# A change to a kernel

A Trainium2 kernel in Tile for eight cores. Each change is traced through the code before it is run; then its result is given, and at the end why.

## The inputs

From the reference program:

~~~python
kernel_name = 'mk_decoder_preln_d1_seqx_r8_5b6403'
~~~

The reference program's inputs, by name, type and shape, before any split over the cores:

~~~text
x: bfloat16 [32, 128, 128]
ctx_1024: bfloat16 [32, 77, 128]
L0_attn_Wq: bfloat16 [128, 128]
L0_attn_bq: bfloat16 [128]
L0_attn_Wk: bfloat16 [128, 128]
L0_attn_bk: bfloat16 [128]
L0_attn_Wv: bfloat16 [128, 128]
L0_attn_bv: bfloat16 [128]
L0_attn_Wp: bfloat16 [128, 128]
L0_attn_bp: bfloat16 [128]
L0_xattn_Wq: bfloat16 [128, 128]
L0_xattn_bq: bfloat16 [128]
L0_xattn_Wk: bfloat16 [128, 128]
L0_xattn_bk: bfloat16 [128]
L0_xattn_Wv: bfloat16 [128, 128]
L0_xattn_bv: bfloat16 [128]
L0_xattn_Wo: bfloat16 [128, 128]
L0_xattn_bo: bfloat16 [128]
L0_ffn_Wg: bfloat16 [128, 8]
L0_ffn_bg: bfloat16 [8]
L0_ffn_W1: bfloat16 [8, 128, 512]
L0_ffn_b1: bfloat16 [8, 512]
L0_ffn_W2: bfloat16 [8, 512, 128]
L0_ffn_b2: bfloat16 [8, 128]
L0_ffn_gamma: bfloat16 [128]
L0_ffn_beta: bfloat16 [128]
~~~

## The kernel

This version passes the check below.

~~~python
import numpy as np
import ml_dtypes
from contextlib import ExitStack
from concourse import bass, mybir
from concourse.libnrt import (
    PhysicalAddress,
    get_dma_mask_from_physical,
    logical_to_physical_core_id,
)
BF = mybir.dt.bfloat16
F32 = mybir.dt.float32
ACT = mybir.ActivationFunctionType
OP = mybir.AluOpType
AX = mybir.AxisListType
ET = mybir.EngineType
SHARD = ("core_a", "core_b", "hbm")
PSUM = bass.MemoryType.PSUM
NK = 77
VW = 56
SC = float(1.0 / np.sqrt(8.0))
def input_shard_spec():
    return {"x": (SHARD, None, None), "ctx_1024": (SHARD, None, None)}
def _consts():
    d = np.arange(128)
    inv = 1.0 / 10000.0 ** (np.arange(0, 8, 2, dtype=np.float32) / 8)
    fr = np.arange(128, dtype=np.float32)[None, :] * inv[(d % 8) // 2][:, None]
    cos = np.cos(fr)
    sin = np.sin(fr) * np.where(d % 2 == 0, -1.0, 1.0)[:, None]
    f32 = np.concatenate([cos, sin], axis=1).astype(np.float32)
    mask = np.zeros((128, 4, 128), np.float32)
    for j in range(4):
        mask[(d % 32) // 8 == j, j, :] = 1.0
    bf = np.concatenate([np.eye(128, dtype=np.float32), mask.reshape(128, 512)], axis=1)
    return f32, bf.astype(ml_dtypes.bfloat16)
def kernel(tc, ins, outs):
    nc = tc.nc
    out = outs[0]
    f32c, bfc = _consts()
    d_f32 = nc.inline_tensor(f32c, name="c_f32")
    d_bf = nc.inline_tensor(bfc, name="c_bf")
    P = lambda s: "L0_" + s
    with ExitStack() as ctx:
        cpool = ctx.enter_context(tc.tile_pool(name="const", bufs=1))
        wk = ctx.enter_context(tc.tile_pool(name="work", bufs=2))
        hp = ctx.enter_context(tc.tile_pool(name="hid", bufs=3))
        ps_s = ctx.enter_context(tc.tile_pool(name="ps_s", bufs=2, space=PSUM))
        ps_m = ctx.enter_context(tc.tile_pool(name="ps_m", bufs=3, space=PSUM))
        ps_w = ctx.enter_context(tc.tile_pool(name="ps_w", bufs=1, space=PSUM))
        ctx.enter_context(tc.manual_schedule())
        def ct(name, shape, dt=BF):
            return cpool.tile(shape, dt, name=name)
        def mps(shape, dt=F32):
            return ps_m.tile(shape, dt, name="mp", tag="mp")
        sp = nc.sync
        xb = ct("xb", [128, 4, 128])
        cb = ct("cb", [128, 640])
        cf = ct("cf", [128, 256], F32)
        ident = cb[:, 0:128]
        mask4 = cb[:, 128:640].rearrange("p (j t) -> p j t", j=4)
        cosT, sinT = cf[:, 0:128], cf[:, 128:256]
        ones = ct("ones", [128, 256])
        nc.vector.memset(ones[:], 1.0)
        nhalf = ct("nhalf", [128, 2], F32)
        nc.vector.memset(nhalf[:], -0.5)
        eps = ct("eps", [128, 1], F32)
        nc.vector.memset(eps[:], 1e-5)
        rows = ct("rows", [128, 10, 128])
        BQ, BK, BQS, BKS, BV, BP, CQ, CK, CV, CO = range(10)
        nc.gpsimd.memset(rows[:], 0.0)
        xv = ins["x"][:, :, :].rearrange("b t d -> t b d")
        sp.dma_start(out=xb[:, 0:2, :], in_=xv[:, 0:2, :])
        sp.dma_start(out=xb[:, 2:4, :], in_=xv[:, 2:4, :])
        sp.dma_start(out=cb[:], in_=d_bf[:, :])
        def loadw(name, key, eng=sp):
            t = ct(name, [128, 128])
            eng.dma_start(out=t[:], in_=ins[P(key)][:, :])
            return t
        def loadrow(i, key, eng=sp):
            eng.dma_start(out=rows[0:1, i, :], in_=ins[P(key)][None, :])
        wq = loadw("wq", "attn_Wq")
        wkk = loadw("wk", "attn_Wk")
        loadrow(BQ, "attn_bq")
        loadrow(BK, "attn_bk")
        sp.dma_start(out=cf[:], in_=d_f32[:, :])
        wv = loadw("wv", "attn_Wv")
        loadrow(BV, "attn_bv")
        cx = ct("cx", [NK, 4, 128])
        sp.dma_start(out=cx[:], in_=ins["ctx_1024"][:, :, :].rearrange("b k d -> k b d"))
        w2r = ct("w2r", [128, 4, 128])
        WK2, WV2, WQ2, WO2 = range(4)
        def loadx(i, key):
            sp.dma_start(out=w2r[:, i, :], in_=ins[P("xattn_" + key)][:, :])
        loadx(WK2, "Wk")
        loadx(WV2, "Wv")
        loadx(WQ2, "Wq")
        loadx(WO2, "Wo")
        loadrow(CK, "xattn_bk")
        loadrow(CV, "xattn_bv")
        wp = loadw("wp", "attn_Wp")
        loadrow(BP, "attn_bp")
        loadrow(CQ, "xattn_bq")
        loadrow(CO, "xattn_bo")
        xp = ct("xp", [128, 2, 2, 128])
        for p in range(2):
            sp.dma_start(
                out=xp[:, p],
                in_=ins["x"][2 * p : 2 * p + 2, :, :].flatten().rearrange("(t i d) -> t i d", i=2, d=128),
            )
        w1 = ct("w1", [128, 8, 512])
        wl = ct("wl", [128, 8, 512])
        wg = ct("wg", [128, 8])
        wgl = ct("wgl", [128, 8])
        w2 = ct("w2", [128, 8, 4, 128])
        b2 = ct("b2", [128, 2, 128])
        gam = ct("gam", [128, 128])
        bet = ct("bet", [128, 128])
        nc.gpsimd.memset(b2[:], 0.0)
        W1 = ins[P("ffn_W1")]
        sp.dma_start(out=wg[0:127, :], in_=ins[P("ffn_Wg")][0:127, :])
        sp.dma_start(out=wg[127:128, :], in_=ins[P("ffn_bg")][None, :])
        sp.dma_start(out=wgl[:], in_=ins[P("ffn_Wg")][127:128, :].to_broadcast([128, 8]))
        sp.dma_start(out=w1[0:127, :, :], in_=W1[:, 0:127, :].rearrange("e d h -> d e h"))
        sp.dma_start(out=w1[127:128, :, :], in_=ins[P("ffn_b1")][:, :].unsqueeze(0))
        sp.dma_start(
            out=wl[:], in_=W1[:, 127:128, :].rearrange("e o h -> o e h").to_broadcast([128, 8, 512])
        )
        sp.dma_start(
            out=w2[:], in_=ins[P("ffn_W2")][:, :, :].rearrange("e (c p) d -> p e c d", p=128)
        )
        for b in range(2):
            sp.dma_start(out=b2[8 * b : 8 * b + 8, b, :], in_=ins[P("ffn_b2")][:, :])
        sp.dma_start(out=gam[:], in_=ins[P("ffn_gamma")][None, :].to_broadcast([128, 128]))
        sp.dma_start(out=bet[:], in_=ins[P("ffn_beta")][None, :].to_broadcast([128, 128]))
        onesp = ct("onesp", [128, VW])
        nc.gpsimd.memset(onesp[:], 0.0)
        nc.gpsimd.memset(onesp[:, 24:32], 1.0)
        va = ct("va", [128, 4, 16, VW])
        vx = ct("vx", [NK, 4, 16, VW])
        for p in range(2):
            nc.vector.memset(va[:, 2 * p : 2 * p + 2], 0.0)
        xhb = [ct(f"xhb{p}", [128, 2, 128]) for p in range(2)]
        cbb = [ct(f"cbb{p}", [128, 128]) for p in range(2)]
        every = [ct(f"every{p}", [128, 8, 2, 128]) for p in range(2)]
        wsw = ct("wsw", [128, 2, 128])
        def swap(copy, dst, src):
            o = dst.rearrange("p (c s) -> p c s", s=2)
            v = src.rearrange("p (c s) -> p c s", s=2)
            copy(out=o[:, :, 0], in_=v[:, :, 1])
            copy(out=o[:, :, 1], in_=v[:, :, 0])
        def ln_moments(srcs, mv=None):
            n = len(srcs)
            st = wk.tile([128, n, 6], F32, name="st", tag=f"st{n}")
            if mv is None:
                mv = wk.tile([128, n, 2], F32, name="mv", tag=f"mv{n}", bufs=4)
            for i, src in enumerate(srcs):
                nc.vector.bn_stats(out=st[:, i, :], in_=src)
            for i in range(n):
                nc.vector.bn_aggr(out=mv[:, i, :], in_=st[:, i, :])
            return mv
        def ln_stats(srcs, into=None):
            n = len(srcs)
            mv = ln_moments(srcs, into and into[0])
            ve = wk.tile([128, n], F32, name="ve", tag=f"ve{n}")
            nc.vector.tensor_scalar(
                out=ve[:].unsqueeze(2), in0=mv[:, :, 1:2], scalar1=1e-5, scalar2=None, op0=OP.add
            )
            rs = into[1] if into else wk.tile([128, n], F32, name="rs", tag=f"rs{n}", bufs=4)
            nc.gpsimd.tensor_tensor(out=rs[:], in0=ve[:], in1=nhalf[:, 0:n], op=OP.pow)
            return mv, rs
        def ln_apply(dst, src, mv, rs, i=0):
            nc.vector.tensor_scalar(
                out=dst,
                in0=src,
                scalar1=mv[:, i, 0:1],
                scalar2=rs[:, i : i + 1],
                op0=OP.subtract,
                op1=OP.mult,
            )
        def turn(shape, dt=F32):
            return ps_w.tile(shape, dt, name="wps", tag="wps")
        wps = turn([128, 512])
        def warm(n, rhs=None):
            rhs = cb[:, 0:512] if rhs is None else rhs
            w = rhs.shape[-1]
            for _ in range(n):
                nc.tensor.matmul(wps[:, 512 - w : 512], ones[:, 0:128], rhs, start=True, stop=True)
        flat = lambda t: t.rearrange("p b t -> p (b t)")
        pself = [[ct(f"ps{b}{h}", [128, 8, 128]) for h in range(2)] for b in range(4)]
        pcross = [[ct(f"pc{b}{h}", [NK, 8, 128]) for h in range(2)] for b in range(4)]
        xhT = [ct(f"xhT{p}", [128, 2, 128]) for p in range(2)]
        comb = [ct(f"comb{p}", [128, 2, 8], F32) for p in range(2)]
        acc = [ct(f"acc{p}", [128, 2, 128], F32) for p in range(2)]
        xbt = [ct(f"xbt{p}", [128, 2, 128], F32) for p in range(2)]
        xh = [ct(f"xh{p}", [128, 2, 128], F32) for p in range(2)]
        q2m = [ct(f"q2m{b}", [128, 4, 128]) for b in range(4)]
        xn = [ct(f"xn{p}", [128, 2, 128]) for p in range(2)]
        xt = [ct(f"xt{p}", [128, 2, 128]) for p in range(2)]
        n2 = [ct(f"n2{b}", [128, 128]) for b in range(4)]
        t2 = [ct(f"t2{b}", [128, 128]) for b in range(4)]
        qk = ct("qk", [128, 2, 512])
        qm = ct("qm", [128, 4, 4, 128])
        def ln1(p):
            src = [xb[:, 2 * p + b, :] for b in range(2)]
            mv = ln_moments(src)
            lv = wk.tile([128, 2], F32, name="lv", tag="lv")
            nc.scalar.activation(out=lv[:].unsqueeze(2), in_=mv[:, :, 1:2], func=ACT.Ln, bias=eps[:])
            rs = wk.tile([128, 2], F32, name="rs", tag="rs2", bufs=4)
            nc.scalar.activation(out=rs[:], in_=lv[:], func=ACT.Exp, scale=-0.5)
            sts1[p] = src, mv, rs
        def ln1_apply(p):
            src, mv, rs = sts1[p]
            for b in range(2):
                ln_apply(xn[p][:, b, :], src[b], mv, rs, b)
        def tr1(p):
            pt = mps([128, 2, 128], BF)
            for b in range(2):
                nc.tensor.transpose(pt[:, b, :], xn[p][:, b, :], ident)
            nc.scalar.copy(out=xt[p][:], in_=pt[:])
        def proj(p):
            if p == 0:
                pq = ps_s.tile([128, 4, 256], F32, name="pq", tag="s")
                qs = [pq[:, i, :] for i in range(4)]
                halves = [pq[:, 0:2, :], pq[:, 2:4, :]]
            else:
                halves = [mps([128, 2, 256]) for _ in range(2)]
                qs = [h[:, i, :] for h in halves for i in range(2)]
            for i, (w, r) in enumerate(
                ((wq[:], BQ), (wkk[:], BK), (wsw[:, 0, :], BQS), (wsw[:, 1, :], BKS))
            ):
                nc.tensor.matmul(qs[i], rows[:, r, :], ones[:], start=True, stop=False)
                nc.tensor.matmul(qs[i], w, flat(xt[p][:]), start=False, stop=True)
            return halves
        def rope(p, pq, bs):
            n = len(bs)
            sl = slice(128 * bs[0], 128 * bs[-1] + 128)
            ta = wk.tile([128, 2, n, 128], BF, name="ta", tag=f"ta{n}")
            tb = wk.tile([128, 2, n, 128], BF, name="tb", tag=f"tb{n}")
            for t, i, cs in ((ta, 0, cosT), (tb, 1, sinT)):
                nc.vector.tensor_tensor(
                    out=t[:],
                    in0=pq[i][:, :, sl].rearrange("p i (b t) -> p i b t", b=n),
                    in1=cs.unsqueeze(1).unsqueeze(1).to_broadcast([128, 2, n, 128]),
                    op=OP.mult,
                )
            nc.vector.tensor_tensor(
                out=qk[:, :, 256 * p + sl.start : 256 * p + sl.stop], in0=ta[:].rearrange("p i b t -> p i (b t)"),
                in1=tb[:].rearrange("p i b t -> p i (b t)"), op=OP.add,
            )
            for b in bs:
                nc.vector.tensor_tensor(
                    out=qm[:, 2 * p + b],
                    in0=qk[:, 0:1, 256 * p + 128 * b : 256 * p + 128 * b + 128].to_broadcast([128, 4, 128]),
                    in1=mask4,
                    op=OP.mult,
                )
        def vself(p):
            pv = mps([128, 2, 128])
            for b in range(2):
                nc.tensor.matmul(pv[:, b, :], ones[:, 0:128], rows[:, BV, :], start=True, stop=False)
                nc.tensor.matmul(pv[:, b, :], xt[p][:, b, :], wv[:], start=False, stop=True)
            for b in range(2):
                nc.scalar.copy(out=va[:, 2 * p + b, :, 24:32], in_=pv[:, b, :].rearrange("p (h d) -> p h d", d=8))
        stile = {}
        def smm(i, hf):
            b = i % 4
            if i < 4:
                n, keys, q = 128, qk[:, 1, 128 * b : 128 * b + 128], qm[:, b]
            else:
                n, keys, q = NK, kx[:, b, :], q2m[b][:]
            s = ps_s.tile([128, 2, 512], F32, name="s", tag="s")
            for gg in range(2):
                g = 2 * hf + gg
                nc.tensor.matmul(
                    s[0:n, gg, :],
                    keys[32 * g : 32 * g + 32, :],
                    q[32 * g : 32 * g + 32, :, :].rearrange("p j t -> p (j t)"),
                    start=True,
                    stop=True,
                )
            stile[i, hf] = (s, n)
        def sexp(i, hf):
            s, n = stile.pop((i, hf))
            nc.scalar.activation(
                out=(pself if i < 4 else pcross)[i % 4][hf][:].rearrange("p h t -> p (h t)"),
                in_=s[0:n].rearrange("p a t -> p (a t)"),
                func=ACT.Exp,
                scale=SC,
            )
        def values(po, n, probs, vals):
            for j in range(4):
                for g in range(4):
                    h = 4 * g + j
                    lo = 24 - 8 * j
                    nc.tensor.matmul(
                        po[32 * g : 32 * g + 32, :],
                        onesp[0:n, lo : lo + 32] if vals is None else vals[:, h, lo : lo + 32],
                        probs[h // 8][:, h % 8, :],
                        start=j == 0,
                        stop=j == 3,
                    )
        ots = ct("ots", [128, 4, 128])
        otc = ct("otc", [128, 4, 128])
        sts = [None] * 8
        sts1 = {}
        po = {}
        def fill(ap, n):
            w = ap.shape[-1]
            for _ in range(n):
                nc.tensor.matmul(ap, ones[:, 0:128], cb[:, 0:w], start=True, stop=True)
        def dens(i):
            if i not in po:
                po[i] = mps([128, 2, 128])
            values(po[i][:, 1], 128 if i < 4 else NK, (pself if i < 4 else pcross)[i % 4], None)
        def vals(i):
            b = i % 4
            pv[i] = po[i][:, 0] if i < 7 else mps([128, 128])[:]
            if i < 4:
                values(pv[i], 128, pself[b], va[:, b])
            else:
                values(pv[i], NK, pcross[b], vx[:, b])
        LIM = 1e17
        low = ct("low", [128, 2, 8], F32)
        high = ct("high", [128, 2, 8], F32)
        nc.gpsimd.memset(low[:, 1], 1.0 / LIM)
        nc.gpsimd.memset(high[:, 0], LIM)
        def norm_ln(i):
            lds[i] = wk.tile([128, 128], F32, name="ld", tag="ld")
            nc.scalar.activation(out=lds[i][:], in_=po[i][:, 1], func=ACT.Ln)
        def norm_exp(i):
            rcs[i] = wk.tile([128, 128], F32, name="rc", tag="rc")
            nc.scalar.activation(out=rcs[i][:], in_=lds.pop(i)[:], func=ACT.Exp, scale=-1.0)
        def norm_mul(i):
            ot = ots if i < 4 else otc
            nc.vector.tensor_tensor(out=ot[:, i % 4, :], in0=pv.pop(i), in1=rcs.pop(i)[:], op=OP.mult)
        def spans(i):
            o = po.pop(i) if i < 7 else po[i]
            nc.vector.tensor_reduce(out=low[:, 0, i : i + 1], in_=o[:, 1], axis=AX.X, op=OP.max)
            nc.vector.tensor_reduce(out=high[:, 1, i : i + 1], in_=o[:, 1], axis=AX.X, op=OP.min)
        def x1(i):
            if i not in xps:
                xps[i] = mps([128, 128])
            x = xps[i]
            nc.tensor.matmul(x[:], ident, xb[:, i, :], start=True, stop=False)
            nc.tensor.matmul(x[:], ones[:, 0:128], rows[:, BP, :], start=False, stop=False)
            nc.tensor.matmul(x[:], ots[:, i, :], wp[:], start=False, stop=True)
            sts[i] = ln_stats([x[:]])
        def x2a(p):
            x = xps[4 + p] = wps[:, 256 * p : 256 * p + 256].rearrange("t (i d) -> t i d", i=2)
            for k, bias in enumerate((BP, CO)):
                nc.tensor.matmul(
                    x, ones[:, 0:128], rows[:, bias : bias + 1, :].to_broadcast([128, 2, 128]),
                    start=k == 0, stop=False,
                )
            for i in range(2):
                nc.tensor.matmul(x[:, i, :], ident, xp[:, p, i, :], start=False, stop=False)
                nc.tensor.matmul(
                    x[:, i, :], flat(ots[:, 2 * p : 2 * p + 2])[:, i::2], wp[:], start=False, stop=False
                )
        def x2b(p):
            for i in range(2):
                nc.tensor.matmul(
                    xps[4 + p][:, i, :],
                    flat(otc[:, 2 * p : 2 * p + 2])[:, i::2],
                    w2t[:, WO2, :],
                    start=False,
                    stop=i == 1,
                )
        def x2_stats(p, again=False):
            x = xps[4 + p]
            sts[4 + p] = ln_stats([x[:, i, :] for i in range(2)], sts[4 + p] if again else None)
        def tr2(i):
            pts[i] = mps([128, 128], BF)
            nc.tensor.transpose(pts[i][:], n2[i][:], ident)
        def ap3(p):
            for i in range(2):
                ln_apply(xhb[p][:, i, 0:127], xps[4 + p][:, i, 0:127], *sts[4 + p], i)
        def tr3(p):
            if p == 0:
                pts[4] = ups[0, 1][:, 0, 0:128].bitcast(BF).rearrange("p (i t) -> p i t", i=2)
            else:
                pts[5] = mps([128, 2, 128], BF)[:]
            for i in range(2):
                nc.tensor.transpose(pts[4 + p][:, i, :], xhb[p][:, i, :], ident)
        def evac2(i):
            nc.scalar.copy(out=t2[i][:], in_=pts.pop(i)[:])
        def evac3(p):
            (nc.scalar.copy if p == 0 else nc.vector.tensor_copy)(out=xhT[p][:], in_=pts.pop(4 + p))
        def rest(p):
            for i in range(2):
                ln_apply(xh[p][:, i, :], xps[4 + p][:, i, :], *sts[4 + p], i)
        def rest2(p):
            x = xps[4 + p]
            nc.vector.tensor_tensor(
                out=xbt[p][:], in0=x, in1=bet[:].unsqueeze(1).to_broadcast([128, 2, 128]), op=OP.add
            )
        lds = {}
        pv = {}
        rcs = {}
        xps = {}
        pts = {}
        pqs = {}
        def q2(i):
            pqs[i] = mps([128, 1, 128])
            nc.tensor.matmul(pqs[i][:, 0, :], rows[:, CQ, :], ones[:, 0:128], start=True, stop=False)
            nc.tensor.matmul(pqs[i][:, 0, :], w2t[:, WQ2, :], t2[i][:], start=False, stop=True)
        def mask2(i):
            nc.vector.tensor_tensor(
                out=q2m[i][:], in0=pqs.pop(i)[:].to_broadcast([128, 4, 128]), in1=mask4, op=OP.mult
            )
        gts = {}
        def gate_c(p):
            pl = mps([128, 2, 8])
            for b in range(2):
                nc.tensor.matmul(pl[:, b, :], xhT[p][:, b, :], wg[:], start=True, stop=True)
            lg = wk.tile([128, 2, 8], F32, name="lg", tag="lg")
            nc.vector.tensor_copy(out=lg[:], in_=pl[:])
            mx = wk.tile([128, 2, 8], F32, name="mx", tag="mx")
            for b in range(2):
                nc.vector.max(out=mx[:, b, :], in_=lg[:, b, :])
            lc = wk.tile([128, 2, 8], F32, name="lc", tag="lc")
            sel = wk.tile([128, 2, 8], F32, name="sel", tag="sel")
            sm = wk.tile([128, 2, 1], F32, name="sm", tag="sm")
            nc.vector.tensor_tensor(out=sm[:], in0=mx[:, :, 0:1], in1=mx[:, :, 1:2], op=OP.add)
            nc.vector.tensor_tensor(
                out=sel[:], in0=lg[:], in1=mx[:, :, 1:2].to_broadcast([128, 2, 8]), op=OP.is_ge
            )
            nc.vector.scalar_tensor_tensor(
                out=lc[:], in0=sm[:].to_broadcast([128, 2, 8]), scalar=-0.5, in1=lg[:], op0=OP.mult, op1=OP.add
            )
            gts[p] = lc, sel
        def gate_t(p):
            lc, sel = gts.pop(p)
            th = wk.tile([128, 2, 8], F32, name="th", tag="th")
            nc.scalar.activation(out=th[:], in_=lc[:], func=ACT.Tanh)
            nc.vector.scalar_tensor_tensor(
                out=th[:], in0=th[:], scalar=1.0, in1=sel[:], op0=OP.add, op1=OP.mult
            )
            nc.vector.tensor_scalar(out=comb[p][:], in0=th[:], scalar1=0.5, scalar2=None, op0=OP.mult)
            nc.vector.tensor_copy(
                out=cbb[p][:, 0:16], in_=comb[p][:].rearrange("p b e -> p (b e)")
            )
        def gate_b(p):
            pt = mps([128, 128], BF)
            nc.tensor.transpose(pt[:], cbb[p][:], ident)
            cT = wk.tile([128, 128], BF, name="cT", tag="cT")
            nc.vector.tensor_copy(out=cT[:], in_=pt[:])
            gts[p] = cT
        def gate_d(p):
            cT = gts.pop(p)
            pb = mps([128, 2, 128])
            nc.tensor.matmul(flat(pb[:]), cT[:], flat(b2[:]), start=True, stop=True)
            nc.vector.tensor_tensor(out=acc[p][:], in0=pb[:], in1=acc[p][:], op=OP.add)
        hts = {}
        ups = {}
        pys = {}
        def up_mm(p, e, between=None):
            if (p, e) not in ups:
                ups[p, e] = ps_s.tile([128, 4, 256], F32, name="hs", tag="s")
            s = ups[p, e]
            for c in range(4):
                nc.tensor.matmul(
                    s[:, c, :], w1[:, e, c * 128 : (c + 1) * 128], flat(xhT[p][:]), start=True, stop=True
                )
                if c == 0 and between:
                    between()
        def up_act(p, e):
            s = ups.pop((p, e))
            hts[p, e] = hp.tile([128, 4, 256], BF, name="hT", tag="hT")
            nc.scalar.activation(
                out=hts[p, e][:].rearrange("p c t -> p (c t)"),
                in_=s[:].rearrange("p c t -> p (c t)"),
                func=ACT.Gelu,
            )
        def up(p, e):
            up_mm(p, e)
            up_act(p, e)
        def up_halves(e):
            up_mm(1, e)
            s = ups.pop((1, e))
            for b in range(2):
                hts[1, e, b] = hp.tile([128, 4, 128], BF, name="hTh", tag=f"hTh{b}", bufs=1)
                nc.scalar.activation(out=hts[1, e, b][:], in_=s[:, :, 128 * b : 128 * b + 128], func=ACT.Gelu)
        def down_half(e, b):
            whole = hts.get((1, e))
            hT = hts[1, e, b][:] if whole is None else whole[:, :, 128 * b : 128 * b + 128]
            if (e, b) == (5, 1):
                py = turn([128, 128])
            elif (e, b) == (6, 0):
                py = ps_s.tile([128, 128], F32, name="pyl", tag="s")
            else:
                py = mps([128, 128])
            for c in range(4):
                nc.tensor.matmul(py[:], hT[:, c, :], w2[:, e, c, :], start=c == 0, stop=c == 3)
            nc.vector.scalar_tensor_tensor(
                out=acc[1][:, b, :], in0=py[:], scalar=comb[1][:, b, e : e + 1], in1=acc[1][:, b, :],
                op0=OP.mult, op1=OP.add,
            )
        def up_parts(p, e):
            hts[p, e] = hp.tile([128, 4, 256], BF, name="hT", tag="hT")
            ss = []
            for c in range(4):
                if c % 2 == 0:
                    ss.append(mps([128, 2, 256]))
                nc.tensor.matmul(
                    ss[-1][:, c % 2, :], w1[:, e, c * 128 : (c + 1) * 128], flat(xhT[p][:]), start=True, stop=True
                )
            for k, s in enumerate(ss):
                nc.scalar.activation(out=hts[p, e][:, 2 * k : 2 * k + 2, :], in_=s[:], func=ACT.Gelu)
        def last():
            for e in (5, 6, 7):
                for b in range(2):
                    down_half(e, b)
            mv = ln_moments([acc[1][:, b, :] for b in range(2)])
            lv = wk.tile([128, 2], F32, name="lv", tag="lv")
            rs = wk.tile([128, 2], F32, name="rs", tag="rs2", bufs=4)
            for b in range(2):
                nc.scalar.activation(out=lv[:, b : b + 1], in_=mv[:, b, 1:2], func=ACT.Ln, bias=eps[:])
            for b in range(2):
                nc.scalar.activation(out=rs[:, b : b + 1], in_=lv[:, b : b + 1], func=ACT.Exp, scale=-0.5)
            z = wk.tile([128, 2, 128], F32, name="z", tag="z")
            for b in range(2):
                nc.vector.scalar_tensor_tensor(
                    out=z[:, b, :], in0=acc[1][:, b, :], scalar=mv[:, b, 0:1], in1=gam[:],
                    op0=OP.subtract, op1=OP.mult,
                )
            for b in range(2):
                nc.vector.scalar_tensor_tensor(
                    out=mine[1][:, b, :], in0=z[:, b, :], scalar=rs[:, b : b + 1], in1=xbt[1][:, b, :],
                    op0=OP.mult, op1=OP.add,
                )
        def down(p, e):
            hT = hts.pop((p, e))
            py = mps([128, 2, 128])
            for b in range(2):
                for c in range(4):
                    nc.tensor.matmul(
                        py[:, b, :],
                        hT[:, c, 128 * b : 128 * b + 128],
                        w2[:, e, c, :],
                        start=c == 0,
                        stop=c == 3,
                    )
            pys[p, e] = py
        def addto(p, e):
            py = pys.pop((p, e))
            for b in range(2):
                nc.vector.scalar_tensor_tensor(
                    out=acc[p][:, b, :],
                    in0=py[:, b, :],
                    scalar=comb[p][:, b, e : e + 1],
                    in1=(xh if e == 0 else acc)[p][:, b, :],
                    op0=OP.mult,
                    op1=OP.add,
                )
        mine = [ct(f"mine{p}", [128, 2, 128]) for p in range(2)]
        def finish(p):
            mv, rs = ln_stats([acc[p][:, b, :] for b in range(2)])
            z = wk.tile([128, 2, 128], F32, name="z", tag="z")
            for b in range(2):
                nc.gpsimd.tensor_scalar(
                    out=z[:, b, :], in0=acc[p][:, b, :], scalar1=mv[:, b, 0:1], scalar2=rs[:, b : b + 1],
                    op0=OP.subtract, op1=OP.mult,
                )
            nc.gpsimd.tensor_tensor(
                out=z[:], in0=z[:], in1=gam[:].unsqueeze(1).to_broadcast([128, 2, 128]), op=OP.mult
            )
            nc.gpsimd.tensor_tensor(out=mine[p][:], in0=z[:], in1=xbt[p][:], op=OP.add)
        def send(p, cc):
            ev = every[p][:]
            for arm in tc.SwitchCoreId([ET.Pool]):
                rank = arm.logical % 8
                node = arm.node_id_4
                base = arm.logical - rank
                phys = [logical_to_physical_core_id(base + r, node, trn_type="TRN2") for r in range(8)]
                if rank == 0:
                    n = sum(bin(get_dma_mask_from_physical(phys[r], phys[0])).count("1") for r in range(1, 8))
                    if p == 0:
                        cc.wait_entry_barrier(synchronizes=[every[0][:], every[1][:]])
                    nc.gpsimd.tensor_copy(out=ev[:, 0], in_=mine[p][:])
                    cc.wait_inc(cc.sems[p], n, acquire=[ev])
                else:
                    pa = PhysicalAddress.from_phys(phys[0], node_id=node)
                    cc.remote_dma(
                        ev[:, rank],
                        mine[p][:],
                        remote_sem=cc.sems[p],
                        pid=pa.pnc,
                        routing_id=pa.rid,
                        dma_engine_mask=get_dma_mask_from_physical(phys[rank], phys[0]),
                    )
        def store(p):
            ov = out[:, :, :].flatten().rearrange("(r q t k) -> q t r k", r=8, q=2, t=128)
            nc.sync.dma_start(out=ov[p], in_=every[p][:].rearrange("t r i d -> t r (i d)"))
        def w1sub(e):
            nc.gpsimd.tensor_tensor(out=w1[0:127, e], in0=w1[0:127, e], in1=wl[0:127, e], op=OP.subtract)
        within = ct("within", [128, 2, 8])
        flag = ct("flag", [1, 1], F32)
        ALL = int(np.float32(128).view(np.int32))
        def guard_cmp():
            nc.vector.tensor_tensor(out=within[:], in0=low[:], in1=high[:], op=OP.is_le)
        def guard_flag():
            pf = mps([1, 16])
            nc.tensor.matmul(
                pf[:], ones[:, 0:1], within[:].rearrange("p a b -> p (a b)"), start=True, stop=True
            )
            nc.vector.tensor_reduce(out=flag[:], in_=pf[:], axis=AX.X, op=OP.min)
        gq = ct("gq", [128, 128])
        gkm = ct("gkm", [128, 4, 128])
        gv = ct("gv", [128, 16, VW])
        gx = ct("gx", [128, 128])
        gd = ct("gd", [128, 2, 4, 128], F32)
        gp = ct("gp", [128, 2, 4, 128])
        def safe_attention(n, q, k, v, probs, o):
            nc.vector.tensor_copy(out=gv[0:n], in_=v)
            nc.vector.tensor_tensor(
                out=gkm[:, :, 0:n], in0=k.to_broadcast([128, 4, n]), in1=mask4[:, :, 0:n], op=OP.mult
            )
            for hf in range(2):
                s = ups[0, hf][:].rearrange("p (a c) t -> p a (c t)", a=2)
                for gg in range(2):
                    g = 2 * hf + gg
                    nc.tensor.matmul(
                        s[:, gg, 0 : 4 * n],
                        q[32 * g : 32 * g + 32, :],
                        gkm[32 * g : 32 * g + 32, :, 0:n],
                        start=True,
                        stop=True,
                    )
                sv = s[:, :, 0 : 4 * n].rearrange("p a (j t) -> p a j t", j=4)
                mx = wk.tile([128, 2, 4, 1], F32, name="gm", tag="gm")
                nc.vector.tensor_reduce(out=mx[:, :, :, 0], in_=sv, axis=AX.X, op=OP.max)
                nc.vector.tensor_tensor(
                    out=gd[:, :, :, 0:n], in0=sv, in1=mx[:].to_broadcast([128, 2, 4, n]), op=OP.subtract
                )
                nc.scalar.activation(out=gd[:, :, :, 0:n], in_=gd[:, :, :, 0:n], func=ACT.Exp, scale=SC)
                den = wk.tile([128, 2, 4, 1], F32, name="gn", tag="gn")
                nc.vector.tensor_reduce(out=den[:, :, :, 0], in_=gd[:, :, :, 0:n], axis=AX.X, op=OP.add)
                nc.vector.reciprocal(out=den[:], in_=den[:])
                nc.vector.tensor_tensor(
                    out=gp[:, :, :, 0:n], in0=gd[:, :, :, 0:n], in1=den[:].to_broadcast([128, 2, 4, n]), op=OP.mult
                )
                pt = mps([128, 8, 128], BF)
                for h in range(8):
                    nc.tensor.transpose(pt[0:n, h, :], gp[:, h // 4, h % 4, 0:n], ident)
                nc.scalar.copy(out=probs[hf][:], in_=pt[0:n])
            po = mps([128, 1, 128])
            values(po[:, 0], n, probs, gv[0:n])
            nc.vector.tensor_copy(out=o, in_=po[:])
        def safe_batch(b):
            at = bass.ds(b * 128, 128)
            one = bass.ds(b, 1)
            nc.vector.tensor_copy(out=gq[:], in_=qk[:, 0, at])
            nc.vector.tensor_copy(out=gx[:], in_=xb[:, one, :])
            safe_attention(128, gq[:], qk[:, 1:2, at], va[:, one], pself[0], ots[:, one, :])
            nc.vector.tensor_copy(out=gq[:], in_=ots[:, one, :])
            x = mps([128, 128])
            nc.tensor.matmul(x[:], ident, gx[:], start=True, stop=False)
            nc.tensor.matmul(x[:], ones[:, 0:128], rows[:, BP, :], start=False, stop=False)
            nc.tensor.matmul(x[:], gq[:], wp[:], start=False, stop=True)
            ln_apply(n2[0][:], x[:], *ln_stats([x[:]]))
            tr2(0)
            evac2(0)
            q2(0)
            nc.vector.tensor_copy(out=gq[:], in_=pqs.pop(0)[:, 0, :])
            safe_attention(NK, gq[:], kx[:, one, :], vx[:, one], pcross[0], otc[:, one, :])
        nc.scalar.preload_act_table_set("natural_log_exp_and_others")
        warm(18, ones[:])
        ln1(0)
        ln1(1)
        ln1_apply(0)
        swap(nc.scalar.copy, wsw[:, 0, :], wq[:])
        swap(nc.scalar.copy, wsw[:, 1, :], wkk[:])
        swap(nc.gpsimd.tensor_copy, rows[:, BQS, :], rows[:, BQ, :])
        swap(nc.gpsimd.tensor_copy, rows[:, BKS, :], rows[:, BK, :])
        tr1(0)
        ln1_apply(1)
        warm(1)
        pq0 = proj(0)
        nc.gpsimd.memset(vx[:], 0.0)
        for p in range(2):
            nc.gpsimd.memset(xhb[p][:, :, 127:128], 1.0)
            nc.gpsimd.memset(cbb[p][:], 0.0)
        for p in range(2):
            nc.gpsimd.memset(every[p][:], 0.0)
        rope(0, pq0, [0])
        tr1(1)
        vself(0)
        pq1 = proj(1)
        rope(0, pq0, [1])
        smm(0, 0)
        sexp(0, 0)
        rope(1, pq1, [0, 1])
        warm(2)
        smm(0, 1)
        sexp(0, 1)
        vself(1)
        smm(1, 0)
        w2t = ct("w2t", [128, 4, 128])
        cxt = ct("cxt", [128, 4, NK])
        kx = ct("kx", [128, 4, NK])
        def ctx_w():
            pt = turn([128, 4, 128], BF)
            for i in range(4):
                nc.tensor.transpose(pt[:, i, :], w2r[:, i, :], ident)
            nc.vector.tensor_copy(out=w2t[:], in_=pt[:])
        def ctx_t():
            pt = turn([128, 4, 80], BF)
            for b in range(4):
                nc.tensor.transpose(pt[:, b, 0:NK], cx[:, b, :], ident[0:NK, 0:NK])
            nc.vector.tensor_copy(out=cxt[:], in_=pt[:, :, 0:NK])
        def ctx_k():
            pk = turn([128, 4, NK])
            nc.tensor.matmul(
                pk[:], rows[:, CK, :], ones[:, 0:NK].unsqueeze(1).to_broadcast([128, 4, NK]), start=True, stop=False
            )
            nc.tensor.matmul(pk[:], w2t[:, WK2, :], cxt[:], start=False, stop=True)
            nc.vector.tensor_copy(out=kx[:], in_=pk[:])
        def ctx_v(bs):
            n = len(bs)
            pv = turn([NK, n, 128])
            for k, b in enumerate(bs):
                nc.tensor.matmul(pv[:, k, :], ones[:, 0:NK], rows[:, CV, :], start=True, stop=False)
                nc.tensor.matmul(pv[:, k, :], cxt[:, b, :], w2t[:, WV2, :], start=False, stop=True)
            nc.vector.tensor_copy(
                out=vx[:, bs[0] : bs[-1] + 1, :, 24:32], in_=pv[:].rearrange("p b (h d) -> p b h d", d=8)
            )
        ctx_w()
        for i in range(1, 9):
            dens(i - 1)
            if i < 7:
                vals(i - 1)
            if 3 <= i <= 6:
                q2(i - 3)
                mask2(i - 3)
            if 2 <= i <= 5:
                ln_apply(n2[i - 2][:], xps[i - 2][:], *sts[i - 2])
            if i < 8:
                smm(i, 1)
                sexp(i, 0)
            if i == 1:
                xps[0] = mps([128, 128])
                fill(xps[0][:], 5)
            if i == 8:
                for e in range(2):
                    ups[0, e] = ps_s.tile([128, 4, 256], F32, name="hs", tag="s")
                tr3(0)
            norm_ln(i - 1)
            if i == 8:
                evac3(0)
            norm_exp(i - 1)
            if i == 8:
                vals(7)
                break
            if i == 7:
                vals(6)
            norm_mul(i - 1)
            if i == 7:
                ap3(0)
            spans(i - 1)
            sexp(i, 1)
            if i < 7:
                if i > 2:
                    wps = turn([128, 512])
                    warm(1)
                smm(i + 1, 0)
            if i == 6:
                x2a(0)
                x2b(0)
                x2_stats(0)
            if 2 <= i <= 5:
                tr2(i - 2)
                evac2(i - 2)
            if i <= 4:
                x1(i - 1)
            if i == 7:
                po[7] = mps([128, 2, 128])
                fill(flat(po[7][:]), 2)
            if i == 1:
                ctx_t()
            if i == 2:
                ctx_k()
            if i in (3, 4):
                ctx_v([2 * i - 6, 2 * i - 5])
            if i == 5:
                warm(2)
            if i == 2:
                nc.gpsimd.tensor_tensor(out=wg[0:127], in0=wg[0:127], in1=wgl[0:127], op=OP.subtract)
            for e in {3: (0,), 4: (1,), 5: (2, 3), 6: (), 7: (4, 5)}.get(i, ()):
                w1sub(e)
        spare = ups[0, 0][:].rearrange("p c t -> p (c t)")[:, 0:512]
        x2a(1)
        spans(7)
        guard_cmp()
        nc.scalar.preload_act_table_set("gelu_and_others")
        up_mm(0, 0, guard_flag)
        norm_mul(7)
        up_mm(0, 1)
        sound = nc.values_load(flag[0:1, 0:1].bitcast(mybir.dt.int32), min_val=0, max_val=ALL)
        with tc.If(sound != ALL):
            nc.scalar.preload_act_table_set("natural_log_exp_and_others")
            with tc.For_i(0, 4, 1) as b:
                safe_batch(b)
            x2a(0)
            x2b(0)
            x2_stats(0, True)
            x2a(1)
            ap3(0)
            tr3(0)
            evac3(0)
            up_mm(0, 0)
            up_mm(0, 1)
            nc.scalar.preload_act_table_set("gelu_and_others")
        w1sub(6)
        w1sub(7)
        gate_c(0)
        up_act(0, 0)
        x2b(1)
        x2_stats(1)
        rest(0)
        up_act(0, 1)
        gate_t(0)
        up_parts(0, 2)
        down(0, 0)
        addto(0, 0)
        up(0, 3)
        up(0, 4)
        down(0, 1)
        addto(0, 1)
        rest(1)
        nc.gpsimd.tensor_copy(out=xhb[1][:, :, 0:127], in_=xh[1][:, :, 0:127])
        down(0, 2)
        addto(0, 2)
        seq = [(0, e) for e in range(8)] + [(1, e) for e in range(8)]
        with tc.collective(
            replica_groups=[list(range(8))], shared_outs=[every[0][:], every[1][:]], sems=2
        ) as cc:
            for i in range(3, 13):
                up(*seq[i + 2])
                if i == 3:
                    gate_b(0)
                if i == 10:
                    gate_b(1)
                if i == 4:
                    tr3(1)
                    evac3(1)
                if i == 12:
                    down_half(4, 0)
                    up_halves(7)
                    down_half(4, 1)
                    break
                down(*seq[i])
                addto(*seq[i])
                if i == 5:
                    gate_c(1)
                if i == 6:
                    gate_t(1)
                    rest2(0)
                if i == 7:
                    gate_d(0)
                    finish(0)
                    send(0, cc)
                    store(0)
                if i == 11:
                    gate_d(1)
                if i == 9:
                    rest2(1)
            nc.scalar.preload_act_table_set("natural_log_exp_and_others")
            last()
            send(1, cc)
        store(1)
~~~

## The check

Each version is built for the chip and then run in the instruction-level simulator with its race detector on. The run must end, and the outputs must be finite and agree with the reference within bounds. A version can fail by a data race, a semaphore race, a deadlock, NaN or inf, wrong values, a read of memory that it has not written, or a refusal by the build. The simulator fills memory that was never written with NaN and refuses most reads of bytes that still belong to an earlier tile. Tile gives a tile its slot at its first write; tiles of one tag take their slots in the order in which the code first writes them, while other ready work may be reordered; a deadlock over slots is found when the kernel is built.

## Change 1, to the kernel above

~~~diff
--- before.py
+++ after.py
@@ -157,11 +157,11 @@
             for i in range(n):
                 nc.vector.bn_aggr(out=mv[:, i, :], in_=st[:, i, :])
             return mv
-        def ln_stats(srcs, into=None):
+        def ln_stats(srcs, into=None, eng=nc.vector):
             n = len(srcs)
             mv = ln_moments(srcs, into and into[0])
             ve = wk.tile([128, n], F32, name="ve", tag=f"ve{n}")
-            nc.vector.tensor_scalar(
+            eng.tensor_scalar(
                 out=ve[:].unsqueeze(2), in0=mv[:, :, 1:2], scalar1=1e-5, scalar2=None, op0=OP.add
             )
             rs = into[1] if into else wk.tile([128, n], F32, name="rs", tag=f"rs{n}", bufs=4)
@@ -554,7 +554,7 @@
                 )
         mine = [ct(f"mine{p}", [128, 2, 128]) for p in range(2)]
         def finish(p):
-            mv, rs = ln_stats([acc[p][:, b, :] for b in range(2)])
+            mv, rs = ln_stats([acc[p][:, b, :] for b in range(2)], None, nc.gpsimd)
             z = wk.tile([128, 2, 128], F32, name="z", tag="z")
             for b in range(2):
                 nc.gpsimd.tensor_scalar(
@@ -564,7 +564,9 @@
             nc.gpsimd.tensor_tensor(
                 out=z[:], in0=z[:], in1=gam[:].unsqueeze(1).to_broadcast([128, 2, 128]), op=OP.mult
             )
-            nc.gpsimd.tensor_tensor(out=mine[p][:], in0=z[:], in1=xbt[p][:], op=OP.add)
+            sts[6] = z
+        def finish_b(p):
+            nc.gpsimd.tensor_tensor(out=mine[p][:], in0=sts[6][:], in1=xbt[p][:], op=OP.add)
         def send(p, cc):
             ev = every[p][:]
             for arm in tc.SwitchCoreId([ET.Pool]):
@@ -773,8 +775,7 @@
             if i <= 4:
                 x1(i - 1)
             if i == 7:
-                po[7] = mps([128, 2, 128])
-                fill(flat(po[7][:]), 2)
+                x2a(1)
             if i == 1:
                 ctx_t()
             if i == 2:
@@ -788,7 +789,6 @@
             for e in {3: (0,), 4: (1,), 5: (2, 3), 6: (), 7: (4, 5)}.get(i, ()):
                 w1sub(e)
         spare = ups[0, 0][:].rearrange("p c t -> p (c t)")[:, 0:512]
-        x2a(1)
         spans(7)
         guard_cmp()
         nc.scalar.preload_act_table_set("gelu_and_others")
@@ -838,7 +838,7 @@
                 up(*seq[i + 2])
                 if i == 3:
                     gate_b(0)
-                if i == 10:
+                if i == 8:
                     gate_b(1)
                 if i == 4:
                     tr3(1)
@@ -854,15 +854,17 @@
                     gate_c(1)
                 if i == 6:
                     gate_t(1)
+                    gate_d(0)
+                if i == 7:
+                    finish(0)
+                if i == 9:
+                    gate_d(1)
+                if i == 10:
                     rest2(0)
-                if i == 7:
-                    gate_d(0)
-                    finish(0)
+                    finish_b(0)
                     send(0, cc)
                     store(0)
                 if i == 11:
-                    gate_d(1)
-                if i == 9:
                     rest2(1)
             nc.scalar.preload_act_table_set("natural_log_exp_and_others")
             last()
~~~

### Trace

1. The diff in order.
- `ln_stats` gains `eng=nc.vector`, and the `ve` add goes through `eng`.
- `finish` passes `None, nc.gpsimd`; its last add moves to `finish_b`, with `z` kept in `sts[6]`.
- At i == 7 of the attention loop, `po[7] = mps(...)` and its `fill` go, and `x2a(1)` takes their place; the later `x2a(1)` is removed. This touches tag `mp` and the `wps` bank.
- `gate_b(1)` moves from trip 10 to 8, `gate_d(0)` from 7 to 6, `gate_d(1)` from 11 to 9, `rest2(0)` from 6 to 10, and `rest2(1)` from 9 to 11.
- `finish_b(0)`, `send(0, cc)` and `store(0)` sit at trip 10. `finish(0)` stays at 7.

2. Is the `ve` add legal on GpSimd? The call is `eng.tensor_scalar(out=ve[:].unsqueeze(2), in0=mv[:, :, 1:2], scalar1=1e-5, scalar2=None, op0=OP.add)`. Both `ve` and `mv` come from `wk`, an SBUF pool, shape [128,2,1] in fp32. The Trainium skill's PSUM page bars GpSimd from PSUM, and no PSUM operand appears here. The same engine runs `tensor_scalar` in `finish` with pointer scalars; an immediate is the simpler form. The default `nc.vector` binds at the `def`, after `nc = tc.nc`. With `into` None, `into and into[0]` is None, so `mv` is allocated as before. `x2_stats` passes `into` as second argument and still gets the vector engine.

3. Is Pool-to-Pool order on `ve` sound? The next instruction is `nc.gpsimd.tensor_tensor(out=rs[:], in0=ve[:], ...)`. The skill's GPSIMD page warns about partitions written by a different core; both instructions use partitions 0 to 127 alike, so core k reads only what core k wrote, and the tracked RAW on the `ve` tile adds its own wait. The same holds for the `z` chain.

4. Does `sts[6]` collide? `sts = [None] * 8`. Writers are `sts[i]` in `x1` for i 0..3 and `sts[4 + p]` for 4 and 5. Slot 6 has one writer, `finish(0)` at trip 7, and one reader, `finish_b(0)` at trip 10. Tag `z` has `bufs=2`; its only other tile is in `last()`, written after trip 12, so the first `z` is intact at trip 10.

5. What did `po[7] = mps(...)` supply? At i == 8, `dens(7)` runs `if i not in po: po[i] = mps([128, 2, 128])`, so the name exists. `dens` writes `po[7][:, 1]` only; half 0 is now never written. Who reads half 0? `vals(7)` takes `mps([128, 128])[:]` because i is not below 7; `norm_ln(7)` reads `po[i][:, 1]`; `spans(7)` reads `o[:, 1]` twice. Nobody touches `[:, 0]`, so no NaN comes from it. The first matmul of each quadrant in `values` has `start=j == 0`, so the removed fill did not prepare the bits either.

6. Tag `mp` order around there: trip 6 writes `po[5]` and `pqs[3]`; trip 7 writes `po[6]`, with `pv[6]` as its half 0. Trip 8 writes `po[7]`, then the `pv[7]` tile. With three slots, `po[7]` and `pv[7]` can take those of `po[5]`, released by `norm_mul(5)` and `spans(5)` in trip 6, and of `pqs[3]`, read by `mask2(3)` in trip 6. Both releases lie ahead of the requests. The allocation order equals the old one.

7. `x2a(1)` at trip 7: which bank and data? The last `wps = turn([128, 512])` is at i == 6 (`i < 7` and `i > 2`), followed by `warm(1)`, `x2a(0)`, `x2b(0)`, `x2_stats(0)`. Now `x2a(1)` writes columns 256:512. Its inputs are `ones`, `ident`, `wp`, `xp[:, 1]`, `rows` and `ots[:, 2:4]`; `norm_mul(2)` ran at i = 3 and `norm_mul(3)` at i = 4. All are written.

8. Does its `start=k == 0` break an open group? By the skill's PSUM page, it clears the bits of the whole bank in all four quadrants but leaves the data. The `x2a(0)` group was finished by `x2b(0)` in trip 6, and columns 0:256 receive no further accumulation. Conversely, does anything start in that bank between trip 7 and `x2b(1)`? `turn` and `warm` do not run at 7 or 8; `tr3(0)` goes to `ups[0, 1]`; `up_mm` and the guard use `s` and `mp`. In the `If`, `x2a(0)` clears the bits, but `x2a(1)` is then redone in full after new `ots`. The group stays whole on the path that skips the `If`.

9. Can `x2a(1)` collide with `ap3(0)`, which reads columns 0:256 on VectorE? They share the one `wps` tile, where Tile serialises same-bank pairs of two engines. Does that make a cycle? `ap3(0)` follows `norm_mul(6)` on VectorE, which needs `vals(6)` on TensorE and `norm_exp(6)` on ScalarE; all come before `x2a(1)`. It also needs the Pool `pow` of trip 6, which depends on nothing later. TensorE waits, then proceeds.

10. Gates. `gate_b(0)` at trip 3 sets `gts[0] = cT`; `gate_d(0)` pops it at trip 6. `acc[0]` was first written by `addto(0, 0)` before the collective, and at trip 6 holds e 0..6 of `seq[6] = (0, 6)`. The bias term is added, then trip 7 adds (0,7) and `finish(0)` reads. The sum is complete.
For p = 1: `gate_c(1)` at 5, `gate_t(1)` at 6 writes `cbb[1]`, `gate_b(1)` at 8 puts the second `cT` slot in use, `gate_d(1)` pops at 9. `acc[1]` is first written at trip 8 (`seq[8] = (1, 0)`), and `gate_d(1)` follows `addto(1, 1)` in trip 9. At trip 8 `gate_b(1)` precedes `down(1, 0)`, but it does not touch `acc`. Each `mp` tile here is consumed by VectorE directly after its matmuls, so three slots suffice.

11. `rest2` reads `xps[4 + p]` in the `wps` bank, now at trips 10 and 11. The next tile of that tag is `turn([128, 128])` in `down_half(5, 1)`, which only `last()` reaches. Trip 12 runs `down_half(4, ...)`, which uses `mps`. So the old bytes still belong to `wps` at trip 11, and `x2b(1)` was long before. `xbt[1]` is written at 11 and read in `last()`.

12. Trip 10 order: `rest2(0)` writes `xbt[0]`, `finish_b(0)` reads it with `z` and writes `mine[0]`, `send(0, cc)` reads `mine[0]`, `store(0)` reads `every[0]`. The loop passes i = 10, breaking only at 12. Semaphore use is unaltered: index p = 0, the same count `n`, and `send(1)` still follows. Pool has no later work before `send(1)` that another engine awaits, so rank 0 blocking in `wait_inc` starves nobody. Every rank reaches its own `send(0)` without needing another's.

13. Weighing: no fault was found. The riskiest new access is the moved `x2a(1)`, whose start clears a bank still read by `ap3(0)` and `rest(0)`; it is closed by the finished group `x2b(0)` at trip 6 and by `wps` being one tracked tile. The half-written `po[7]` closes on the `o[:, 1]` reads. A small doubt remains over the GpSimd form with `scalar2=None`. The forecast is a pass.

Verdict before the run: it passes the check (chance of passing: 88 in 100).

### Result

The version passed the check.

## Why change 1 passed

A near version read memory that it had not written, or went out of bounds:

~~~text
concourse.bass_interp.WorkerFailure: Worker process crashed during simulation: 1 (exit code 1), 2 (exit code 1), 3 (exit code 1), 4 (exit code 1), 5 (exit code 1), 6 (exit code 1), 7 (exit code 1), 8 (exit code 1)
Worker 1 raised RuntimeError: Attempt to read data for sbuf tensor xbt0_212 (id: 60) accessed memory that's uninitialized
(The other workers' errors are in this exception's `raised`, and on stderr.)
~~~

From that version to this one:

~~~diff
--- before.py
+++ after.py
@@ -565,5 +565,7 @@
                 out=z[:], in0=z[:], in1=gam[:].unsqueeze(1).to_broadcast([128, 2, 128]), op=OP.mult
             )
-            nc.gpsimd.tensor_tensor(out=mine[p][:], in0=z[:], in1=xbt[p][:], op=OP.add)
+            sts[6] = z
+        def finish_b(p):
+            nc.gpsimd.tensor_tensor(out=mine[p][:], in0=sts[6][:], in1=xbt[p][:], op=OP.add)
         def send(p, cc):
             ev = every[p][:]
@@ -856,10 +858,11 @@
                 if i == 7:
                     finish(0)
-                    send(0, cc)
-                    store(0)
                 if i == 9:
                     gate_d(1)
                 if i == 10:
                     rest2(0)
+                    finish_b(0)
+                    send(0, cc)
+                    store(0)
                 if i == 11:
                     rest2(1)
~~~

The easiest place to break was `xbt[0]`. Change 1 moves `rest2(0)`, its only writer, to trip 10, while `finish(0)` stays at trip 7. In the near version `finish(0)` still ended with the add that reads `xbt[p][:]`, so the read came three trips before the first write. The message names exactly that tensor: `xbt0_212` "accessed memory that's uninitialized".

The passing version cuts `finish` off at `sts[6] = z` and puts the add in `finish_b`. Trip 10 then runs `rest2(0)`, `finish_b(0)`, `send(0, cc)`, `store(0)` in that order, so `mine[0]` is complete before it is sent. In the kernel before the change, `rest2(0)` at trip 6 ahead of `finish(0)` at trip 7 gave the same protection. The deciding rule comes from the message and the check: a read such as this add's needs an earlier write of the tile in code order.

The held `z` survives three trips because its slot is released only after its last access, the read in `finish_b(0)`; the tag's only other tile is in `last()`. `sts[6]` has no other writer, since `sts` is otherwise filled at 0 to 5.

The trace in hindsight. The forecast was right. Step 12 decided it: `rest2(0)` writes `xbt[0]` before `finish_b(0)` reads it; step 4 adds that `z` lives until then. Step 13 ranked `x2a(1)` as the riskiest access instead; the near run shows that the `xbt[0]` order was the live hazard.

Step 12 is false in "rank 0 blocking in `wait_inc`": by default `wait_inc` executes nothing and holds no engine. It announces the count, and later accesses to `ev`, such as `store(0)`, wait for it. The conclusion there is unchanged.

The run settles step 13's doubt for the build and the simulator: GpSimd `tensor_scalar` with `scalar2=None` is accepted. The chip was not run.

To carry over. When a block that writes a tile is moved to a later trip, find every reader of that tile and check that each one, including the last line of a helper called earlier, now comes after the write.
